# A change to a kernel

A Trainium2 kernel in raw Bass. Each change is traced through the code before it is run; then its result is given, and at the end why.

## The inputs

From the reference program:

~~~python
kernel_name = 'mk_lm_tower_d4_tok_ids256_r4_a9d2ee'
~~~

The reference program's inputs, by name, type and shape:

~~~text
x: int32 [16, 256]
L0_tok_emb: float32 [50257, 64]
L0_tok_W: float32 [64, 64, 9]
L0_tok_b: float32 [64]
L0_attn_Wq: float32 [64, 64]
L0_attn_Wkv: float32 [128, 64]
L0_attn_Wproj: float32 [64, 64]
L0_attn_bproj: float32 [64]
L0_ffn_route_id: int32 [64]
L0_ffn_Wi: float32 [128, 64]
L0_ffn_bi: float32 [128]
L0_ffn_Wr: float32 [2, 16, 128, 128]
L0_ffn_br: float32 [2, 16, 128]
L0_ffn_Ws: float32 [2, 1, 128, 128]
L0_ffn_bs: float32 [2, 1, 128]
L0_ffn_Wo: float32 [64, 128]
L0_ffn_bo: float32 [64]
L1_attn_Wq: float32 [64, 64]
L1_attn_bq: float32 [64]
L1_attn_Wk: float32 [64, 64]
L1_attn_bk: float32 [64]
L1_attn_Wv: float32 [64, 64]
L1_attn_bv: float32 [64]
L1_attn_Wl: float32 [64, 64]
L1_attn_bl: float32 [64]
L1_attn_gamma: float32 [64]
L1_attn_beta: float32 [64]
L1_ffn_gamma: float32 [64]
L1_ffn_beta: float32 [64]
L1_ffn_Wr: float32 [64, 8]
L1_ffn_br: float32 [8]
L1_ffn_W1: float32 [8, 64, 128]
L1_ffn_b1: float32 [8, 128]
L1_ffn_W2: float32 [8, 128, 64]
L1_ffn_b2: float32 [8, 64]
L2_attn_W_Q: float32 [256, 64]
L2_attn_W_K: float32 [64, 64]
L2_attn_W_V: float32 [64, 64]
L2_attn_wq: float32 [4, 64]
L2_attn_wk: float32 [64]
L2_attn_wv: float32 [64]
L2_attn_Wg0: float32 [64, 128]
L2_attn_bg0: float32 [64]
L2_attn_Wg1: float32 [64, 128]
L2_attn_bg1: float32 [64]
L2_attn_Wout: float32 [64, 128]
L2_attn_bout: float32 [64]
L2_ffn_router_w: float32 [8, 64]
L2_ffn_w1: float32 [8, 64, 64]
L2_ffn_b1: float32 [8, 64]
L2_ffn_w2: float32 [8, 64, 64]
L2_ffn_b2: float32 [8, 64]
L3_attn_h0: float32 [64, 64, 1]
L3_attn_numerators: float32 [2, 64, 64, 8]
L3_attn_denumerator: float32 [64, 64, 8]
L3_ffn_attention_mask: float32 [8, 1, 1, 1024]
L3_ffn_wr: float32 [64, 1]
L3_ffn_br: float32 [1]
L3_ffn_w1: float32 [64, 256]
L3_ffn_b1: float32 [256]
L3_ffn_w2: float32 [256, 64]
L3_ffn_b2: float32 [64]
~~~

## The kernel

This version passes the check below. Parts that the changes do not touch are left out, as marked.

~~~python
from contextlib import ExitStack
import concourse.bass as bass
from concourse import mybir
F32 = mybir.dt.float32
BF16 = mybir.dt.bfloat16
I32 = mybir.dt.int32
ALU = mybir.AluOpType
ACT = mybir.ActivationFunctionType
AX = mybir.AxisListType.X
P = 128
B, T, D = 16, 256, 64
CHUNKS = B // 2
U = T // P
G4 = 2 * U
CW = G4 * D
W = 4
ITERS = CHUNKS // W
# ... lines 18 to 23 left out
def bcast(ap, axis, n):
    ap = ap.unsqueeze(axis)
    shape = list(ap.shape)
    shape[axis] = n
    return ap.broadcast_to(shape)
def chunk_of(H, it, w):
    return H[:, bass.ds(it * (W * CW) + w * CW, CW)]
def groups(ap):
    return ap.rearrange("p (g f) -> p g f", f=D)
def diagonal(ap, n, step, width):
    out = ap[:, 0:n * width].rearrange("p (n k) -> p n k", k=width).copy()
    (part, row, col) = out.ap
# ... lines 36 to 42 left out
def staircase(engine, stages, depth, then=None):
    def one_round(it, ahead):
        for n in range(W - 1, W - 1 + depth):
            staircase_step(stages, it, n)
            if ahead and n >= depth:
                staircase_step(stages, it + 1, n - depth)
            if then:
                then(it, ahead, n)
# ... lines 51 to 55 left out
class NormBuffers:
    def __init__(self, nc, ctx, prefix):
        def buf(name, shape):
            return ctx.enter_context(nc.sbuf_tensor(f"{prefix}_{name}", shape, F32))
        n = W * G4
        self.st = buf("halves", [P, n, 6])
        self.gap, self.mean, self.var, self.rstd = (buf(x, [P, n]) for x in ("gap", "mean", "var", "rstd"))
        self.xc, self.xn = buf("xc", [P, W, G4, D]), buf("xn", [P, W, G4, D])
class Norm:
    def __init__(self, nc, prefix, buffers):
        self.S = semaphores(nc, prefix, NORM_SEMAPHORES)
        self.st, self.gap, self.mean, self.var, self.rstd, self.xc, self.xn = (
            buffers.st, buffers.gap, buffers.mean, buffers.var, buffers.rstd, buffers.xc, buffers.xn)
        self.prepared, self.centre_only = False, False
        self.gain, self.eps = 1.0, EPS
def norm_stats(nc, v, S, x_of, N, it):
    for w in range(W):
        for g in range(G4):
            ins = nc.vector.bn_stats(N.st[:, w * G4 + g, :], x_of(w)[:, g, :])
    ins.then_inc(S["norm_halves"], 1)
    v.wait_ge(S["norm_halves"], it + 1)
    mean_e, mean_o, m2_e, m2_o = (N.st[:, :, k] for k in (1, 4, 2, 5))
    nc.vector.tensor_tensor(N.gap[:], mean_e, mean_o, ALU.subtract).then_inc(S["norm_sums"], 1)
    nc.vector.tensor_tensor(N.mean[:], mean_e, mean_o, ALU.add).then_inc(S["norm_sums"], 1)
    nc.vector.tensor_tensor(N.var[:], m2_e, m2_o, ALU.add).then_inc(S["norm_sums"], 1)
    v.wait_ge(S["norm_sums"], it * 3 + 3)
    nc.vector.tensor_tensor(N.gap[:], N.gap[:], N.gap[:], ALU.mult).then_inc(S["norm_scaled"], 1)
    nc.vector.tensor_scalar(N.mean[:], N.mean[:], 0.5, None, ALU.mult).then_inc(S["norm_scaled"], 1)
    nc.vector.tensor_scalar(N.var[:], N.var[:], N.gain / D, N.eps, ALU.mult, ALU.add).then_inc(S["norm_scaled"], 1)
    v.wait_ge(S["norm_scaled"], it * 3 + 3)
    nc.vector.scalar_tensor_tensor(N.var[:], N.gap[:], N.gain * 0.25, N.var[:], ALU.mult, ALU.add).then_inc(S["norm_var"], 1)
def norm_rstd(nc, pool, S, C, N, it):
    pool.wait_ge(S["norm_var"], it + 1)
    nc.gpsimd.tensor_tensor(N.rstd[:], N.var[:], C.minus_half[:], ALU.pow).then_inc(S["norm_rstd"], 1)
def norm_centre(nc, v, S, x_of, N, xc):
    for w in range(W):
        nc.vector.tensor_tensor(xc[:, w], x_of(w), bcast(N.mean[:, w * G4:(w + 1) * G4], 2, D), ALU.subtract)\
            .then_inc(S["norm_centred"], 1)
def norm_apply(nc, v, S, x_of, N, xc, xn, it):
    norm_centre(nc, v, S, x_of, N, xc)
    for w in range(W):
        v.wait_ge(S["norm_centred"], it * W + w + 1)
        v.wait_ge(S["norm_rstd"], it + 1)
        nc.vector.tensor_tensor(xn[:, w], xc[:, w], bcast(N.rstd[:, w * G4:(w + 1) * G4], 2, D), ALU.mult)\
            .then_inc(S["normed"], 1)
def prepare_next(nc, v, H, C, stats, apply):
    N, x_of = C.next_norm, lambda w: groups(chunk_of(H, 0, w))
    N.prepared = True
# ... lines 104 to 113 left out
        S = semaphores(nc, "tok",
                        "ids windows_read winT_low winT_high winT_ps0 winT_ps1 winT2_low winT2_high "
                        "tailT yT_ps yT y_ps h_new")
        sb = lambda name, shape, dt=F32: ctx.enter_context(nc.sbuf_tensor(name, shape, dt))
        ids = sb("tok_ids", [P, CHUNKS * G4], I32)
        slots = W + 2
        slot = lambda it, w: it * W + w if w < slots - W else w - it * (slots - W)
# ... lines 121 to 212 left out
            def one_round(it, last):
                for w in range(W):
                    v.wait_ge(S["winT_ps0"], it * W + w + 1)
                    nc.vector.tensor_copy(winT[:, w, 0, :], PS[w][:, 0, :]).then_inc(S["winT_low"], 1)
                for w in range(W):
                    v.wait_ge(S["winT_ps1"], it * W + w + 1)
                    nc.vector.tensor_copy(winT[:, w, 2, :], PS[w][:, 0, :]).then_inc(S["winT2_low"], 1)
                if last:
                    prepare_next(nc, v, H, C, True, True)
                for w in range(W):
                    v.wait_ge(S["y_ps"], it * W + w + 1)
                    nc.vector.tensor_tensor(groups(chunk_of(H, it, w)), groups(PS[w][:, 0, 0:CW]),
                                            bcast(C["tok_b"], 1, G4), ALU.add).then_inc(S["h_new"], 1)
                v.wait_ge(S["h_new"], it * W + W)
# ... lines 227 to 231 left out
        S = semaphores(nc, "lin",
                        "ones qk_ps neg expneg qk ctx_ps cm attn_ps den inv aT proj_ps proj h_new xT_ps xT v_ps "
                        "v1")
        sb = lambda name, shape, dt=F32: ctx.enter_context(nc.sbuf_tensor("lin_" + name, shape, dt))
        N, xc, xn = C.norm, C.norm.xc, C.norm.xn
# ... lines 237 to 242 left out
        num = sb("num", [P, W, U * P])
        inv = sb("inv", [P, W, U * P])
        aT = sb("aT", [P, W, U, P])
        block = ctx.enter_context(nc.Block())
        hx = lambda it: (lambda w: groups(chunk_of(H, it, w)))
# ... lines 248 to 302 left out
                nc.vector.tensor_tensor(x, x, groups(num[:, w]), ALU.add).then_inc(S["h_new"], 1)
# ... lines 304 to 381 left out
SEGS = 2 * T // SEG
# ... lines 383 to 385 left out
        self.nc, self.dram = nc, dram
# ... lines 387 to 389 left out
        self.loaded = [ctx.enter_context(nc.semaphore(f"rff_loaded{c}")) for c in range(CHUNKS)]
        self.shared = ctx.enter_context(nc.sbuf_tensor("rff_shared", [P, 2 * HID], F32))
        self.bias = ctx.enter_context(nc.sbuf_tensor("rff_bias", [P, CHUNKS, 2, SEGS], F32))
# ... lines 393 to 413 left out
        S = semaphores(nc, "rff",
                        "h_new z0_ps z1_ps z0 z1 o_ps xT_ps xT hid_ps h0 h1 h2 oT_ps oT")
        sb = lambda name, shape, dt=F32: ctx.enter_context(nc.sbuf_tensor("rff_" + name, shape, dt))
        N, xc, xn = C.norm, C.norm.xc, C.norm.xn
        S.update(N.S)
        bias = C.experts.bias
# ... lines 420 to 424 left out
        hx = lambda it: (lambda w: groups(chunk_of(H, it, w)))
# ... lines 426 to 444 left out
            def normalise(it):
                norm_stats(nc, v, S, hx(it), N, it)
                norm_apply(nc, v, S, hx(it), N, xc, xn, it)
            def one_round(it, ahead):
                for l in range(2):
                    for w in range(W):
                        v.wait_ge(C.experts.added[it * W + w], 2)
                        v.wait_ge(S["z0_ps"] if l == 0 else S["z1_ps"], it * W + w + 1)
                        z = hT[l + 1][:, w].rearrange("p (j n) -> p j n", n=SEG)
                        nc.vector.tensor_tensor(z, PS[w][:, l, :].rearrange("p (j n) -> p j n", n=SEG),
                                                bcast(bias[:, it * W + w, l, :], 2, SEG), ALU.add)\
                            .then_inc(S["z0"] if l == 0 else S["z1"], 1)
                    if l == 0 and ahead:
                        normalise(it + 1)
                    elif l == 0:
                        prepare_next(nc, v, H, C, True, True)
                for w in range(W):
                    v.wait_ge(S["o_ps"], it * W + w + 1)
                    x = hx(it)(w)
                    nc.vector.tensor_tensor(x, x, groups(PS[w][:, 1, 0:CW]), ALU.add).then_inc(S["h_new"], 1)
                v.wait_ge(S["h_new"], it * W + W)
# ... lines 466 to 534 left out
def batchnorm_attention(nc, H, PS, C, dram):
    with ExitStack() as ctx:
        S = semaphores(nc, "bna",
                        "zeros h_plus_x bn_var bn_rstd v_ps v score_ps top bound probT_ps probT_low inv out_ps "
                        "scaled attn FT no_sum lower_sum halves aggregated sum1_ps sum1_moved sum2 sum2_ps spread_ps "
                        "bn_mean bn_gap bn_spread bn_gain centred y_ps h_new xT_ps xT qk_ps qk prob probT_high aT_ps aT attnT_ps y")
        sb = lambda name, shape, dt=F32: ctx.enter_context(nc.sbuf_tensor("bna_" + name, shape, dt))
        N, xc, xn = C.norm, C.norm.xc, C.norm.xn
# ... lines 543 to 548 left out
        inv = sb("inv", [P, W, 4])
# ... lines 550 to 559 left out
        both = sb("both", [P, 2])
        mean, var, gain = sb("bn_mean", [P, 1]), sb("bn_var", [P, 1]), sb("bn_gain", [P, 1])
        gap, shift = sb("bn_gap", [P, 1]), sb("bn_shift", [P, 1])
        block = ctx.enter_context(nc.Block())
        hx = lambda it: (lambda w: groups(chunk_of(H, it, w)))
# ... lines 565 to 673 left out
                nc.vector.tensor_tensor(H[:, at], H[:, at], PS[c % W][:, 1, 0:CW], ALU.add).then_inc(S["h_new"], 1)
# ... lines 675 to 718 left out
        def _(pe):
# ... lines 720 to 777 left out
            stages = [(6, turn_output), (5, output), (4, weigh_values), (3, turn_prob), (2, scores),
# ... lines 779 to 800 left out
PARTS = 3
# ... lines 802 to 808 left out
        self.logit, self.d, self.eq, self.first, self.rest, self.second, self.w = (
            sb("gate_" + x, wide) for x in ("logit", "d", "eq", "first", "rest", "second", "w"))
# ... lines 811 to 813 left out
        self.nc, self.v, self.S, self.t = nc, v, S, t
# ... lines 815 to 845 left out
        self.stats, self.apply, self.turn, self.copy, self.logits, self.gate, self.parts, self.expand = (
            stats, apply, turn, copy, logits, gate, parts, expand)
# ... lines 848 to 851 left out
def gelu_moe(nc, H, PS, C, dram, pre, hid, again):
# ... lines 853 to 855 left out
    with ExitStack() as ctx:
        S = semaphores(nc, pre,
                       "y_ps h_plus_x h_new gw_read yT b2_split b2 logit_ps exp gate parts parts_zero identb "
                       "gT_ps gT gelu gate_ps gw sel xT_ps xT hid_ps")
        sb = lambda name, shape, dt=F32: ctx.enter_context(nc.sbuf_tensor(f"{pre}_{name}", shape, dt))
        N, xc, xn = C.norm, C.norm.xc, C.norm.xn
# ... lines 862 to 865 left out
        rest = [sb(f"parts_rest{k}", [P, W * 2, U * E8]) for k in range(2)]
# ... lines 867 to 874 left out
        hx = lambda it: (lambda w: groups(chunk_of(H, it, w)))
        pair_of = lambda ap, pair: ap[:, pair * PAIR:(pair + 1) * PAIR]
        banks = [PS[k // 2][:, k % 2, :] for k in range(2 * W)]
# ... lines 878 to 888 left out
        def _(pool):
            nc.gpsimd.memset(parts[:], 0.0).then_inc(S["parts_zero"], 1)
            def add_x(it):
                for w in range(W):
                    pool.wait_ge(S["normed"], it * W + w + 1)
                    x = hx(it)(w)
                    nc.gpsimd.tensor_tensor(x, x, xn[:, w], ALU.add).then_inc(S["h_plus_x"], 1)
            for it in range(ITERS):
                if it or not N.prepared:
# ... lines 898 to 903 stand in the diff
            gating = Gating(nc, v, S, C["prio"], t)
            def gate_logits(it):
                v.wait_ge(S["logit_ps"], it + 1)
                gating.first(it, ahead_logits.rearrange("p (g e) -> p g e", e=E8), bcast(C[pre + "_br"], 1, W * G4))
# ... lines 908 to 910 left out
            def split(ready, n0, src, out, tmp):
                nc.vector.tensor_copy(out[0], src).then_inc(ready, 1)
                v.wait_ge(ready, n0 + 1)
                nc.vector.tensor_tensor(tmp[0][:], src, out[0], ALU.subtract).then_inc(ready, 1)
# ... lines 915 to 917 left out
                nc.vector.tensor_tensor(tmp[1][:], tmp[0][:], out[1], ALU.subtract).then_inc(ready, 1)
# ... lines 919 to 927 left out
            def ahead(it, i):
# ... lines 929 to 947 left out
                nc.vector.tensor_tensor(x, x, y_bank[pair % 2], ALU.add).then_inc(S["h_new"], 1)
            v.wait_ge(C.sem(pre), C.count(pre))
            split(S["b2_split"], 0, C[pre + "_b2"], [b2b[:, k, :] for k in range(PARTS)], b2r)
            nc.vector.tensor_copy(identb[:], C["ident"]).then_inc(S["identb"], 1)
# ... lines 952 to 982 left out
        def _(act):
            b1 = C[pre + "_b1"]
            def copy_x(it, k):
                act.wait_ge(S["xT_ps"], it * 2 + k + 1)
                out = pair_of(xT, it * 2 + k)
                if again:
                    ins = nc.scalar.activation(out, ahead_bank, ACT.Identity, bias=C[pre + "_beta"],
                                               scale=C[pre + "_gamma"])
# ... lines 991 to 1022 left out
        def _(pe):
            ident = C["ident"]
# ... lines 1025 to 1125 left out
WG = QG + KVG
ROPE = 16
# ... lines 1128 to 1130 left out
BLOCKS = T // BLK
# ... lines 1132 to 1135 left out
def ladder(stages, spacing, then=None):
# ... lines 1137 to 1142 left out
def window_attention(nc, H, PS, C, dram):
    with ExitStack() as ctx:
        S = semaphores(nc, "win",
                        "zeros kv_ms kv_rms ms rms roped v pv_ps0 pv_ps1 tables masks mixed_ps mixed squares kv_sums square_sums kv_rmsed rmsed "
                        "rope_terms qT_ps qT score_ps top shifted prob probT_ps probT inv O0 O1 "
                        "back_terms0 back_terms1 turned0 turned1 OT_ps OT y_ps biased h_new xT_ps xT kv_ps kv q_ps kT_ps kT")
        sb = lambda name, shape, dt=F32: ctx.enter_context(nc.sbuf_tensor("win_" + name, shape, dt))
        N, xc, xn = C.norm, C.norm.xc, C.norm.xn
# ... lines 1151 to 1153 left out
        sq = sb("sq", [P, 2, 2, WG * D])
# ... lines 1155 to 1167 left out
        inv = sb("inv", [P, 2, 2, BLOCKS])
# ... lines 1169 to 1180 left out
        x_of = lambda c: groups(H[:, c * CW:(c + 1) * CW])
        even, odd = slice(0, ROPE, 2), slice(1, ROPE, 2)
        rows = [slice(half * D, (half + 1) * D) for half in range(2)]
# ... lines 1184 to 1319 left out
            def normalise(c):
                w = c - W
                if w < 0:
                    return
                at = slice(w * G4, (w + 1) * G4)
                vec.wait_ge(S["xT_ps"], w + 1)
                nc.vector.tensor_tensor(xc[:, w], x_of(c), bcast(N.mean[:, at], 2, D), ALU.subtract)\
                    .then_inc(S["norm_centred"], 1)
                vec.wait_ge(S["norm_centred"], c + 1)
                vec.wait_ge(S["norm_rstd"], 2)
                nc.vector.tensor_tensor(xn[:, w], xc[:, w], bcast(N.rstd[:, at], 2, D), ALU.mult)\
                    .then_inc(S["normed"], 1)
# ... lines 1332 to 1345 left out
        def _(act):
# ... lines 1347 to 1365 left out
            def copy_qT(c):
                act.wait_ge(S["qT_ps"], c + 1)
                act.wait_ge(S["tables"], 3)
                for j in range(HEADS):
                    ins = nc.scalar.activation(
                        qT[:, c % 2, :, j, :].rearrange("p (u b) q -> p u b q", u=U),
                        PS[c % W][:, :, j * P:(j + 1) * P].rearrange("p u (b q) -> p u b q", q=BLK), ACT.Copy,
                        scale=wqk[:, j:j + 1])
# ... lines 1374 to 1390 left out
        def _(pe):
            ident = C["ident"]
# ... lines 1393 to 1508 left out
                    (198, turn_prob), (213, lambda c: weigh_values(c, 0)), (223, lambda c: weigh_values(c, 1)),
                    (243, turn_output), (260, output)], 57, then)
def gelu_moe_64(nc, H, PS, C, dram):
    gelu_moe(nc, H, PS, C, dram, "m2", 64, False)
ORDER = 8
# ... lines 1514 to 1602 stand in the diff
                                        signs, ALU.mult).then_inc(S["nyq"], 1)
            v.wait_ge(S["nyq"], 2)
            for a in range(2):
                nc.vector.tensor_reduce(nyq[:, a], nyq_terms[:, a], AX, ALU.add).then_inc(S["nyq"], 1)
            v.wait_ge(S["nyq"], 4)
            nc.vector.reciprocal(nyq[:, 1], nyq[:, 1]).then_inc(S["nyq"], 1)
# ... lines 1609 to 1667 stand in the diff
                    nc.vector.tensor_copy(prod[:, :, bass.ds(it * 64 + 16 * r, 8)],
                                          banks[2 * r].rearrange("p (l n) -> p n l", l=8)).then_inc(S["prod_even"], 1)
            with v.Fori(0, PAIRS // 8) as it:
                for r in range(4):
                    v.wait_ge(S["prodT_ps"], it * 4 + r + 1)
                    v.wait_ge(S["x1"], it * 4 + r + 1)
                    pt = banks[r].rearrange("p (m c t x n) -> p c x m t n", m=2, c=2, t=2, x=2)
                    dst = lambda c: Y[:, :, c, bass.ds(it * (8 * 2 * B) + r * (4 * B), 4 * B)]\
                        .rearrange("p t (m n) -> p m t n", m=2)
                    nc.vector.tensor_tensor(dst(0), pt[:, 0, 0], x1[:, r, :, 1], ALU.subtract)
                    nc.vector.tensor_tensor(dst(1), pt[:, 1, 0], x1[:, r, :, 0], ALU.add).then_inc(S["Y"], 1)
            hv = H[:].rearrange("p (c u h f) -> p u h c f", c=CHUNKS, u=U, h=2)
            for k in range(2 * U):
                u, nh = k // 2, k % 2
                v.wait_ge(S["out_ps"], k + 1)
                x = hv[:, u, :, :, nh * PAIRS:(nh + 1) * PAIRS]
                nc.vector.tensor_tensor(x, x, banks[4 + k].rearrange("p (j h c) -> p h c j", h=2, c=CHUNKS), ALU.add)\
                    .then_inc(S["h_new"], 1)
# ... lines 1686 to 1724 stand in the diff
                    nc.scalar.copy(prod[:, :, bass.ds(it * 64 + 16 * r + 8, 8)],
                                   banks[2 * r + 1].rearrange("p (l n) -> p n l", l=8)).then_inc(S["prod_odd"], 1)
            with act.Fori(0, PAIRS // 8) as it:
                for r in range(4):
                    act.wait_ge(S["prodT_ps"], it * 4 + r + 1)
                    nc.scalar.copy(x1[:, r].rearrange("p m c t n -> p (m c) t n"),
                                   banks[r].rearrange("p (mc t x n) -> p x mc t n", t=2, x=2, n=2 * B)[:, 1])\
                        .then_inc(S["x1"], 1)
                act.wait_ge(S["Y"], it * 4 + 4)
# ... lines 1734 to 1792 stand in the diff
                    g = l // 8
                    pe.wait_ge(S["prod_odd"] if g % 2 else S["prod_even"], (g - 8) // 2 + 1)
                cols = slice(l % 8 * D, (l % 8 + 1) * D)
                for tile in range(2):
# ... lines 1797 to 1804 left out
                if l % 8 == 7:
                    ins.then_inc(S["prod_ps"], 1)
            pe.wait_ge(S["prod_even"], LT // 16)
            pe.wait_ge(S["prod_odd"], LT // 16)
            for g in range(PAIRS // 2):
                if g >= 4:
                    pe.wait_ge(S["Y"], g - 3)
# ... lines 1812 to 1826 left out
def depth_ffn(nc, H, PS, C, dram):
    with ExitStack() as ctx:
# ... lines 1829 to 1832 left out
        N, xc, xn = C.norm, C.norm.xc, C.norm.xn
# ... lines 1834 to 1840 left out
        scale = sb("scale", [P, W, 2 * U])
# ... lines 1842 to 1845 left out
        hx = lambda it: (lambda w: groups(chunk_of(H, it, w)))
# ... lines 1847 to 1870 left out
        def _(v):
            v.wait_ge(C.sem("dep"), C.count("dep"))
            before = C["dep_before"].rearrange("p (u n) -> p u n", u=U)
            def one_round(it, ahead):
# ... lines 1875 to 1952 left out
            def one_round(it, first):
                for w in range(W):
                    pe.wait_ge(S["normed"], it * W + w + 1)
                    for u in range(U):
                        ins = nc.tensor.transpose(PS[w][:, 0, u * P:(u + 1) * P],
                                                  xn[:, w, 2 * u:2 * u + 2, :].rearrange("p g f -> p (g f)"), ident)
                    ins.then_inc(S["xT_ps"], 1)
                for w in range(W):
                    pe.wait_ge(S["xT"], it * W + w + 1)
                    if not first:
                        pe.wait_ge(S["ys"], (it - 1) * W + w + 1)
                    for half in range(2):
                        ins = nc.tensor.matmul(PS[w][:, 1, half * T:(half + 1) * T], wr[:, half, :], xT[:, w],
                                               start=True, stop=True)
                    ins.then_inc(S["wb_ps"], 1)
                for w in range(W):
                    for s in range(SLABS):
                        if s == 1:
                            pe.wait_ge(S["wb"], it * W + w + 1)
                        for half in range(2):
                            ins = nc.tensor.matmul(PS[w][:, s, half * T:(half + 1) * T], w1[:, s, half, :], xT[:, w],
                                                   start=True, stop=True)
                        ins.then_inc(S["hid0_ps"] if s == 0 else S["hid1_ps"], 1)
                for w in range(W):
                    pe.wait_ge(S["hid0"], it * W + w + 1)
                    pe.wait_ge(S["hid1"], it * W + w + 1)
                    for half in range(2):
                        for s in range(SLABS):
                            ins = nc.tensor.matmul(PS[w][half * D:(half + 1) * D, 0, 0:T], w2[:, s, :],
                                                   hid[:, w, s, half * T:(half + 1) * T], start=(s == 0),
                                                   stop=(s == SLABS - 1))
                    ins.then_inc(S["yT_ps"], 1)
                for w in range(W):
                    pe.wait_ge(C.sem("base"), C.count("base"))
                    pe.wait_ge(S["yT"], it * W + w + 1)
                    for u in range(U):
                        at = slice(u * P, (u + 1) * P)
                        ins = nc.tensor.transpose(PS[w][:, 1, at], yT[:, w, at], ident)
                    ins.then_inc(S["y_ps"], 1)
# ... lines 1992 to 1994 left out
def lay_out(np, x):
# ... lines 1996 to 2007 left out
    def rows(b):
        return np.repeat(b.reshape(1, -1), P, axis=0)
# ... lines 2010 to 2036 left out
    def lanes(a):
        pad = np.zeros((D - PW, a.shape[1]), f32)
        return np.concatenate([np.tile(a, (PARTS, 1)), pad] * 2)
# ... lines 2040 to 2044 left out
    ):
        c = groups_[pre] = {}
        slabs = E8 * hid // P
        cols = w1.transpose(1, 0, 2).reshape(D, slabs, P)
# ... lines 2049 to 2062 left out
    cos, sin = (np.repeat(fn(angle).astype(f32), 2, axis=1) for fn in (np.cos, np.sin))
# ... lines 2064 to 2087 left out
    for j in range(HEADS):
        part = x[f"L2_attn_Wg{j // 2}"][:, (j % 2) * D:(j % 2 + 1) * D]
# ... lines 2090 to 2098 left out
    slot = np.arange(LT)
# ... lines 2100 to 2102 left out
    forward = np.stack([np.cos(turn), -np.sin(turn)], axis=2)
    forward[:, 0, 1, 0] = (-1.0) ** time
    inverse = np.stack([np.cos(turn), -np.sin(turn)], axis=2) * (2.0 / (2 * T))
    inverse[:, 0, 0, 0] = 1.0 / (2 * T)
    inverse[:, 0, 1, 0] = (-1.0) ** time / (2 * T)
    c["rat_dft"] = forward.reshape(U, P, -1).transpose(1, 0, 2).reshape(P, -1).astype(f32)
# ... lines 2109 to 2120 stand in the diff
    c["rat_h0"] = pairs(x["L3_attn_h0"].reshape(D, D, 1))
    c["rat_signs"] = rows((-1.0) ** np.arange(TAPS)).astype(f32)
    c = groups_["dep"] = {}
    c["dep_w1"] = np.concatenate([each(x["L3_ffn_w1"][:, s * P:(s + 1) * P]) for s in range(SLABS)], axis=1)
    c["dep_wr"] = each(np.repeat(x["L3_ffn_wr"], P, axis=1))
# ... lines 2126 to 2131 left out
    arrays, layout = {}, {}
    for group, columns in groups_.items():
        at, where = 0, {}
# ... lines 2135 to 2145 left out
    arrays["emb"] = np.concatenate([emb[:1]] * (KS // 2) + [emb] + [emb[-1:]] * (KS // 2))
    weights = x["L0_ffn_Wr"].transpose(1, 3, 0, 2).reshape(EXPERTS * P, 2 * HID)
    biases = x["L0_ffn_br"].transpose(1, 2, 0).reshape(EXPERTS * P, 2)
    arrays["routed"] = np.concatenate([weights, biases], axis=1)
    route = x["L0_ffn_route_id"].astype(np.int32).reshape(2, CHUNKS, SEGS // 2)
# ... lines 2151 to 2159 stand in the diff
    def __init__(self, nc, ctx, layout, dram):
# ... lines 2161 to 2168 stand in the diff
                    self.tensors[group], self.rest[group] = shared[:, 0:n], shared[:, n:]
        for group, (width, _) in layout.items():
            if group not in SLOT:
                self.tensors[group] = ctx.enter_context(nc.sbuf_tensor(f"w_{group}", [P, width], F32))[:]
            self.sems[group] = ctx.enter_context(nc.semaphore(f"loaded_{group}"))
    def load(self, sp, group):
        sp.dma_start(self.tensors[group], self.dram["w_" + group]).then_inc(self.sems[group], 16)
    def __getitem__(self, name):
        for group, (_, columns) in self.where.items():
            if name in columns:
                at, width = columns[name]
# ... lines 2180 to 2185 left out
def tower(nc, dram, layout, out):
    with ExitStack() as ctx:
        H = ctx.enter_context(nc.sbuf_tensor("H", [P, CHUNKS * CW], F32))
# ... lines 2189 to 2201 left out
        stages = [
# ... lines 2203 to 2206 left out
            gelu_moe_128,
            window_attention,
            gelu_moe_64,
            rational_convolution,
            depth_ffn,
# ... lines 2212 to 2218 stand in the diff
            if stage is gelu_moe_64:
                coefficients_ctx = ctx.enter_context(ExitStack())
                C.coefficients = Coefficients(nc, coefficients_ctx, dram)
            if stage is token_convolution:
                experts_ctx = ctx.enter_context(ExitStack())
# ... lines 2224 to 2232 left out
def kernel(**inputs):
# ... lines 2234 to 2236 left out
    arrays, layout = lay_out(np, inputs)
    nc = bacc.Bacc("TRN2", target_bir_lowering=False, num_devices=1)
    dram = {}
    for name, a in arrays.items():
        dram[name] = nc.dram_tensor("in_" + name, a.shape, mybir.dt.from_np(a.dtype), kind="ExternalInput").ap()
# ... lines 2242 to 2245 left out
~~~

## The check

Each version is built for the chip and then run in the instruction-level simulator with its race detector on. The run must end, and the outputs must be finite and agree with the reference within bounds. A version can fail by a data race, a semaphore race, a deadlock, NaN or inf, wrong values, a read of memory that it has not written, or a refusal by the build. The simulator fills memory that was never written with NaN and refuses most reads of bytes that still belong to an earlier tile. The race detector takes semaphore waits and drains, with what follows from them, as order. Queue order serves between TensorE's matmuls and transposes, except in the row-tile case below; on another engine it does not order a compute instruction's write after an earlier compute instruction's read, whatever the distance. It also counts as data races, when nothing orders them, two engines on one PSUM bank and 32-partition quadrant, reads included; two matmuls from different row tiles of one tiling mode into one bank and quadrant; and two Pool instructions in which different Q7 cores both read or both write the same 16 partitions, the cores being counted from each operand's start partition. A wait on an engine's compute instruction covers its earlier compute instructions. Most reads of SBUF or PSUM bytes last written under another tensor's name are refused, padding included.

## Change 1, to the kernel above

~~~diff
--- before.py
+++ after.py
@@ -898,6 +898,8 @@
                     norm_rstd(nc, pool, S, C, N, it)
                 if not again:
                     add_x(it)
+            if not again:
+                C.coefficients.multiply(nc, pool)
             prepare_next_rstd(nc, pool, C)
         @block.vector
         def _(v):
@@ -1514,89 +1516,69 @@
 TAPS = ORDER + 1
 LT = T // 2
 PAIRS = D // 2
-STEP = 256
+STEP = 512
 STEPS = D * D // STEP
-RSTEPS = STEPS // ITERS
-AHEAD_STEP = 4
-assert RSTEPS == 2 * W
 class Coefficients:
     def __init__(self, nc, ctx, dram):
         self.dram = dram
         self.hf = ctx.enter_context(nc.sbuf_tensor("rat_hf", [P, 2 * LT * 2 * PAIRS], F32))
-        self.den, self.num = self.hf[:, 0:D * D], self.hf[:, D * D:2 * D * D]
+        self.left, self.right = self.hf[:, 0:D * D], self.hf[:, D * D:2 * D * D]
         self.loaded = ctx.enter_context(nc.semaphore("rat_coefficients_loaded"))
+        self.multiplied = ctx.enter_context(nc.semaphore("rat_coefficients_multiplied"))
     def load(self, sp):
-        sp.dma_start(self.den, self.dram["rat_den"]).then_inc(self.loaded, 16)
-        sp.dma_start(self.num, self.dram["rat_num"]).then_inc(self.loaded, 16)
+        sp.dma_start(self.left, self.dram["rat_left"]).then_inc(self.loaded, 16)
+        sp.dma_start(self.right, self.dram["rat_right"]).then_inc(self.loaded, 16)
+    def multiply(self, nc, pool):
+        pool.wait_ge(self.loaded, 32)
+        for k in range(4):
+            cols = slice(k * D * D // 4, (k + 1) * D * D // 4)
+            nc.gpsimd.tensor_tensor(self.left[:, cols], self.left[:, cols], self.right[:, cols], ALU.mult)\
+                .then_inc(self.multiplied, 1)
 def rational_convolution(nc, H, PS, C, dram):
     with ExitStack() as ctx:
         S = semaphores(nc, "rat",
-                        "xf_zero nyqT ht ht_row zeros sq inv q terms sums nyq coef coef_ps xf_ps hf_ps hf_even "
-                        "hf_odd ends prod_ps prod_even prodT_ps x1 Y out_ps h_new nyq_ps xf prod_odd")
+                        "zeros q_ps coef_ps inv ht xf_ps xf nyq nyq_done hf_ps bias hf_re hf_im ends prod_ps prod_even "
+                        "prod_odd prodT_ps x1 Y out_ps h_new")
         sb = lambda name, shape, dt=F32: ctx.enter_context(nc.sbuf_tensor("rat_" + name, shape, dt))
-        N, xc = C.norm, C.norm.xc
+        N, xc, xn = C.norm, C.norm.xc, C.norm.xn
         S.update(N.S)
-        xd = C.rest["dep"][:, 0:2 * W * CW].rearrange("p (w g a f) -> p w g a f", w=W, g=G4, a=2)
         ht = sb("ht", [P, 2, D * D])
         prod = ht[:].rearrange("p c n -> p (c n)").rearrange("p (n l) -> p n l", l=LT)
         xf = sb("xf", [P, 2, LT, 2, 2, B])
         hf = C.coefficients.hf
         resp = hf[:].rearrange("p (t l c m) -> p t l c m", t=2, l=LT, c=2)
-        at = [2 * D * D]
-        def part(n):
-            at[0] += n
-            return hf[:, at[0] - n:at[0]]
-        den, num = C.coefficients.den, C.coefficients.num
-        dens, sq, direct, cross, sums = (part(2 * 2 * STEP).rearrange("p (s c n) -> p s c n", s=2, c=2) for _ in range(5))
-        q, inv = (part(2 * STEP).rearrange("p (s n) -> p s n", s=2) for _ in range(2))
-        nyq_terms = part(2 * PAIRS * TAPS).rearrange("p (a m k) -> p a m k", a=2, m=PAIRS)
+        pairs = C.coefficients.left
+        inv = hf[:, 2 * D * D:2 * D * D + 2 * STEP].rearrange("p (s n) -> p s n", s=2)
+        nyq_terms = hf[:, 2 * D * D + 2 * STEP:2 * D * D + 2 * STEP + 2 * PAIRS * TAPS]\
+            .rearrange("p (a m k) -> p a m k", a=2, m=PAIRS)
         Y = hf[:, 0:4 * D * B].rearrange("p (t c n) -> p t c n", t=2, c=2)
         x1 = hf[:, 4 * D * B:4 * D * B + 2 * 4 * P].rearrange("p (s m c t n) -> p s m c t n", s=4, m=2, c=2, t=2)
         ends = sb("ends", [P, 2, 2, PAIRS])
         nyq = sb("nyq", [P, 2, PAIRS])
-        nyqT = N.xn[0:PAIRS, 0, 0:2, :].rearrange("p g f -> p (g f)")
+        level = sb("level", [P, PAIRS])
+        bias = sb("bias", [P, PAIRS])
         banks = [PS[k // 2][:, k % 2, :] for k in range(2 * W)]
         block = ctx.enter_context(nc.Block())
-        hx = lambda it: (lambda w: groups(chunk_of(H, it, w)))
+        x_of = lambda c: groups(H[:, c * CW:(c + 1) * CW])
         @block.sync
         def _(sp):
             C.load(sp, "dep")
-            sp.wait_ge(S["nyqT"], 1)
-            half = PAIRS // ITERS
-            for r in range(ITERS):
-                sp.wait_ge(S["ht"], (r + 1) * RSTEPS)
-                sp.dma_start(ht[0:1, 1, r * half * P:(r + 1) * half * P].rearrange("o (m q) -> o m q", q=P),
-                             nyqT[r * half:(r + 1) * half, :]).then_inc(S["ht_row"], 16)
-                sp.wait_ge(S["ht_row"], 16 * (r + 1))
         @block.gpsimd
         def _(pool):
-            nc.gpsimd.memset(xf[:, 0], 0.0).then_inc(S["zeros"], 1)
-            nc.gpsimd.memset(ends[:], 0.0).then_inc(S["zeros"], 1)
-            def one_round(it, ahead):
-                for s in range(RSTEPS):
-                    k = s % 2
-                    pool.wait_ge(S["sq"], it * RSTEPS + s + 1)
-                    if s >= 2:
-                        pool.wait_ge(S["inv"], it * RSTEPS + s - 1)
-                    nc.gpsimd.tensor_tensor(q[:, k], sq[:, k, 0], sq[:, k, 1], ALU.add).then_inc(S["q"], 1)
-                    pool.wait_ge(S["terms"], it * RSTEPS + s + 1)
-                    if s >= 2:
-                        pool.wait_ge(S["ht"], it * RSTEPS + s - 1)
-                    nc.gpsimd.tensor_tensor(sums[:, k, 0], direct[:, k, 0], direct[:, k, 1], ALU.add)
-                    nc.gpsimd.tensor_tensor(sums[:, k, 1], cross[:, k, 0], cross[:, k, 1], ALU.subtract)\
-                        .then_inc(S["sums"], 1)
-                    if ahead and s == AHEAD_STEP:
-                        norm_rstd(nc, pool, S, C, N, it + 1)
-                pool.wait_ge(S["inv"], it * RSTEPS + RSTEPS)
-                pool.wait_ge(S["ht"], it * RSTEPS + RSTEPS)
             if not N.prepared:
                 norm_rstd(nc, pool, S, C, N, 0)
-            with pool.Fori(0, ITERS - 1) as it:
-                one_round(it, True)
-            one_round(ITERS - 1, False)
+            nc.gpsimd.memset(ends[:], 0.0).then_inc(S["zeros"], 1)
+            nc.gpsimd.memset(xf[0:D, :, :, :, 1, :].rearrange("p t l x b -> p (t l x) b"), 0.0).then_inc(S["zeros"], 1)
+            norm_rstd(nc, pool, S, C, N, 1)
+            pool.wait_ge(S["norm_rstd"], 2)
+            nc.gpsimd.memset(xf[D:P, :, :, :, 0, :].rearrange("p t l x b -> p (t l x) b"), 0.0).then_inc(S["zeros"], 1)
+            pool.wait_ge(S["zeros"], 3)
         @block.vector
         def _(v):
             v.wait_ge(C.sem("rat"), C.count("rat"))
+            if not N.prepared:
+                norm_stats(nc, v, S, x_of, N, 0)
+                norm_apply(nc, v, S, x_of, N, xc, xn, 0)
             signs = bcast(C["rat_signs"], 1, PAIRS)
             for a in range(2):
                 nc.vector.tensor_tensor(nyq_terms[:, a], C[("rat_b", "rat_a")[a]].rearrange("p (m k) -> p m k", k=TAPS),
@@ -1609,59 +1591,46 @@
             v.wait_ge(S["nyq"], 5)
             nc.vector.tensor_tensor(nyq[:, 0], nyq[:, 0], nyq[:, 1], ALU.mult).then_inc(S["nyq"], 1)
             v.wait_ge(S["nyq"], 6)
-            nc.vector.tensor_tensor(nyq[:, 0], nyq[:, 0], C["rat_h0"], ALU.add).then_inc(S["nyq"], 1)
-            v.wait_ge(C.coefficients.loaded, 32)
-            nc.vector.tensor_tensor(num[0:TAPS, :], num[0:TAPS, :], den[0:TAPS, :], ALU.mult).then_inc(S["coef"], 1)
-            def finish(it, s):
+            v.wait_ge(S["zeros"], 1)
+            nc.vector.scalar_tensor_tensor(level[:], nyq[:, 0], 1.0 / T, C["rat_h0"], ALU.mult, ALU.add)\
+                .then_inc(S["nyq_done"], 1)
+            nc.vector.tensor_tensor(ends[:, 1, 0, :], nyq[:, 0], C["rat_h0"], ALU.add).then_inc(S["ends"], 1)
+            def ratio(s):
                 k = s % 2
-                v.wait_ge(S["inv"], it * RSTEPS + s + 1)
-                v.wait_ge(S["sums"], it * RSTEPS + s + 1)
-                nc.vector.tensor_tensor(ht[:, :, bass.ds(it * (RSTEPS * STEP) + s * STEP, STEP)], sums[:, k],
-                                        bcast(inv[:, k], 1, 2), ALU.mult).then_inc(S["ht"], 1)
-            def centre(it):
-                norm_stats(nc, v, S, hx(it), N, it)
-                norm_centre(nc, v, S, hx(it), N, xc)
-            def one_round(it, ahead):
-                for w in range(W):
-                    v.wait_ge(S["norm_centred"], it * W + w + 1)
-                    v.wait_ge(S["norm_rstd"], it + 1)
-                    nc.vector.tensor_tensor(xd[:, w], bcast(xc[:, w], 2, 2),
-                                            N.rstd[:, w * G4:(w + 1) * G4].unsqueeze(2).unsqueeze(3)
-                                            .broadcast_to([P, G4, 2, D]), ALU.mult).then_inc(S["normed"], 1)
-                for s in range(RSTEPS):
-                    k = s % 2
-                    n, d = PS[k][:, 0, :].rearrange("p (c n) -> p c n", c=2), dens[:, k]
-                    v.wait_ge(S["coef_ps"], it * RSTEPS + s + 1)
-                    v.wait_ge(S["sq"], it * RSTEPS + s + 1)
-                    if s >= 2:
-                        v.wait_ge(S["sums"], it * RSTEPS + s - 1)
-                    nc.vector.tensor_tensor(direct[:, k], n, d, ALU.mult)
-                    nc.vector.tensor_tensor(cross[:, k, 0], n[:, 1], d[:, 0], ALU.mult)
-                    nc.vector.tensor_tensor(cross[:, k, 1], n[:, 0], d[:, 1], ALU.mult).then_inc(S["terms"], 1)
-                    if s:
-                        finish(it, s - 1)
-                    if ahead and s == AHEAD_STEP:
-                        centre(it + 1)
-                    v.wait_ge(S["q"], it * RSTEPS + s + 1)
-                    nc.vector.reciprocal(inv[:, k], q[:, k]).then_inc(S["inv"], 1)
-                finish(it, RSTEPS - 1)
-                v.wait_ge(S["xf_ps"], it * RSTEPS + RSTEPS)
-            if not N.prepared:
-                centre(0)
-            with v.Fori(0, ITERS - 1) as it:
-                one_round(it, True)
-            one_round(ITERS - 1, False)
-            v.wait_ge(S["zeros"], 2)
-            with v.Fori(0, PAIRS // 8) as it:
-                for r in range(4):
-                    v.wait_ge(S["hf_ps"], it * 8 + 2 * r + 1)
-                    dst = resp[:, :, :, :, bass.ds(it * 8 + 2 * r, 1)].rearrange("p t l c o -> p t c (l o)")
-                    nc.vector.tensor_copy(dst, banks[2 * r].rearrange("p (t c l) -> p t c l", t=2, c=2))\
-                        .then_inc(S["hf_even"], 1)
-            v.wait_ge(S["hf_even"], PAIRS // 2)
-            v.wait_ge(S["hf_odd"], PAIRS // 2)
-            for c in range(2):
-                nc.vector.tensor_copy(ends[:, c, 0, :], resp[:, 0, 0, c, :]).then_inc(S["ends"], 1)
+                v.wait_ge(S["q_ps"], s + 1)
+                nc.vector.reciprocal(inv[:, k], banks[4 + k]).then_inc(S["inv"], 1)
+                v.wait_ge(S["coef_ps"], s + 1)
+                v.wait_ge(S["inv"], s + 1)
+                nc.vector.tensor_tensor(ht[:, :, s * STEP:(s + 1) * STEP], PS[k][:], bcast(inv[:, k], 1, 2), ALU.mult)\
+                    .then_inc(S["ht"], 1)
+            def normalise(c):
+                w = c - W
+                at = slice(w * G4, (w + 1) * G4)
+                v.wait_ge(S["xf_ps"], w + 1)
+                nc.vector.tensor_tensor(xc[:, w], x_of(c), bcast(N.mean[:, at], 2, D), ALU.subtract)\
+                    .then_inc(S["norm_centred"], 1)
+                v.wait_ge(S["norm_centred"], c + 1)
+                v.wait_ge(S["norm_rstd"], 2)
+                nc.vector.tensor_tensor(xn[:, w], xc[:, w], bcast(N.rstd[:, at], 2, D), ALU.mult)\
+                    .then_inc(S["normed"], 1)
+            for s in range(STEPS):
+                ratio(s)
+                if s == 0:
+                    norm_stats(nc, v, S, lambda w: x_of(W + w), N, 1)
+                if 2 <= s < 2 + W:
+                    normalise(s + 2)
+            bend = C["rat_bend"]
+            v.wait_ge(S["nyq_done"], 1)
+            for m in range(PAIRS):
+                bank = banks[m % 8]
+                v.wait_ge(S["hf_ps"], m + 1)
+                nc.vector.tensor_tensor(bias[:, m:m + 1], bank[:, LT:LT + 1], level[:, m:m + 1], ALU.add)\
+                    .then_inc(S["bias"], 1)
+                nc.vector.tensor_copy(resp[:, 0, 1:, 1, m], bank[:, LT + 1:2 * LT])
+                nc.vector.scalar_tensor_tensor(resp[:, 1, :, 1, m], bend, nyq[:, 0, m:m + 1], bank[:, 0:LT], ALU.mult,
+                                               ALU.add).then_inc(S["hf_im"], 1)
+            v.wait_ge(S["hf_re"], PAIRS)
+            nc.vector.tensor_copy(ends[:, 0, 0, :], resp[:, 0, 0, 0, :]).then_inc(S["ends"], 1)
             with v.Fori(0, LT // 8 // 8) as it:
                 for r in range(4):
                     v.wait_ge(S["prod_ps"], it * 8 + 2 * r + 1)
@@ -1686,39 +1655,23 @@
         @block.scalar
         def _(act):
             act.wait_ge(C.sem("rat"), C.count("rat"))
-            act.wait_ge(S["nyq_ps"], 1)
-            nc.scalar.copy(nyqT[:], banks[4][0:PAIRS, 0:P]).then_inc(S["nyqT"], 1)
-            for k in range(LT // 8):
-                nc.scalar.activation(xf[:, 1, k * 8:(k + 1) * 8].rearrange("p l x j b -> p (l x j b)"),
-                                     C["rat_back"][:, 0:8 * D], ACT.Copy, scale=0.0).then_inc(S["xf_zero"], 1)
-            act.wait_ge(S["xf_zero"], LT // 8)
-            act.wait_ge(S["zeros"], 2)
-            with act.Fori(0, ITERS) as it:
-                for s in range(RSTEPS):
-                    k = s % 2
-                    act.wait_ge(S["coef_ps"], it * RSTEPS + s + 1)
-                    if s >= 2:
-                        act.wait_ge(S["q"], it * RSTEPS + s - 1)
-                        act.wait_ge(S["terms"], it * RSTEPS + s - 1)
-                    nc.scalar.copy(dens[:, k].rearrange("p c n -> p (c n)"), PS[k][:, 1, :])
-                    nc.scalar.activation(sq[:, k].rearrange("p c n -> p (c n)"), PS[k][:, 1, :], ACT.Square)\
-                        .then_inc(S["sq"], 1)
-                    act.wait_ge(S["xf_ps"], it * RSTEPS + s + 1)
-                    w, half = s // 2, s % 2
+            for c in range(CHUNKS):
+                act.wait_ge(S["xf_ps"], c + 1)
+                for half in range(2):
                     for j2 in range(2):
-                        rows = slice(j2 * D, (j2 + 1) * D)
-                        dst = xf[rows, :, :, :, j2, bass.ds(it * W + w + CHUNKS * half, 1)]\
-                            .rearrange("p t l x o -> p t x (l o)")
-                        ins = nc.scalar.copy(dst, banks[4 + s % 4][rows, :].rearrange("p (t x l) -> p t x l", t=2, x=2))
-                    ins.then_inc(S["xf"], 1)
-                act.wait_ge(S["q"], it * RSTEPS + RSTEPS)
-                act.wait_ge(S["terms"], it * RSTEPS + RSTEPS)
-            with act.Fori(0, PAIRS // 8) as it:
-                for r in range(4):
-                    act.wait_ge(S["hf_ps"], it * 8 + 2 * r + 2)
-                    dst = resp[:, :, :, :, bass.ds(it * 8 + 2 * r + 1, 1)].rearrange("p t l c o -> p t c (l o)")
-                    nc.scalar.copy(dst, banks[2 * r + 1].rearrange("p (t c l) -> p t c l", t=2, c=2))\
-                        .then_inc(S["hf_odd"], 1)
+                        dst = xf[j2 * D:(j2 + 1) * D, :, :, :, j2, c + CHUNKS * half].rearrange("p t l x -> p t x l")
+                        ins = nc.scalar.copy(dst, banks[6 + c % 2][half * D:(half + 1) * D, :]
+                                             .rearrange("p (t x l) -> p t x l", t=2, x=2))
+                ins.then_inc(S["xf"], 1)
+            act.wait_ge(S["ht"], STEPS)
+            for m in range(PAIRS):
+                bank = banks[m % 8]
+                act.wait_ge(S["hf_ps"], m + 1)
+                nc.scalar.activation(resp[:, 0, :, 0, m], bank[:, 2 * LT:3 * LT], ACT.Identity,
+                                     bias=C["rat_h0"][:, m:m + 1])
+                act.wait_ge(S["bias"], m + 1)
+                nc.scalar.activation(resp[:, 1, :, 0, m], bank[:, 3 * LT:4 * LT], ACT.Identity, bias=bias[:, m:m + 1])\
+                    .then_inc(S["hf_re"], 1)
             with act.Fori(0, LT // 8 // 8) as it:
                 for r in range(4):
                     act.wait_ge(S["prod_ps"], it * 8 + 2 * r + 2)
@@ -1734,59 +1687,49 @@
         @block.tensor
         def _(pe):
             ident = C["ident"]
-            dft9 = C["rat_dft9"].rearrange("p (c l) -> p c l", c=2)
+            spectrum = C["rat_spectrum"].rearrange("p (c l) -> p c l", c=3)
             dft = C["rat_dft"].rearrange("p (u n) -> p u n", u=U)
-            odd = C["rat_odd"].rearrange("p (c n) -> p c n", c=2)
+            sine, cosine = C["rat_sine"], C["rat_cosine"]
             back = C["rat_back"].rearrange("p (t c u n) -> p t c u n", t=2, c=2, u=U)
             pe.wait_ge(C.sem("base"), C.count("base"))
             pe.wait_ge(C.sem("rat"), C.count("rat"))
-            pe.wait_ge(S["nyq"], 7)
-            nc.tensor.transpose(banks[4][0:PAIRS, 0:P], nyq[:, 0], ident).then_inc(S["nyq_ps"], 1)
-            pe.wait_ge(S["coef"], 1)
-            pe.wait_ge(S["nyqT"], 1)
-            with pe.Fori(0, ITERS) as it:
-                for s in range(RSTEPS):
-                    k = s % 2
-                    if s >= 2:
-                        pe.wait_ge(S["terms"], it * RSTEPS + s - 1)
-                        pe.wait_ge(S["sq"], it * RSTEPS + s - 1)
-                    cols = bass.ds(it * (RSTEPS * STEP) + s * STEP, STEP)
-                    for c in range(2):
-                        nc.tensor.matmul(PS[k][:, 0, c * STEP:(c + 1) * STEP], dft9[:, c, :], num[:, cols],
-                                         start=True, stop=True)
-                    for c in range(2):
-                        ins = nc.tensor.matmul(PS[k][:, 1, c * STEP:(c + 1) * STEP], dft9[:, c, :], den[:, cols],
-                                               start=True, stop=True)
-                    ins.then_inc(S["coef_ps"], 1)
-                    w, half = s // 2, s % 2
-                    pe.wait_ge(S["normed"], it * W + w + 1)
-                    if s >= 4:
-                        pe.wait_ge(S["xf"], it * RSTEPS + s - 3)
-                    for u in range(U):
-                        ins = nc.tensor.matmul(banks[4 + s % 4], xd[:, w, 2 * u + half].rearrange("p a f -> p (a f)"),
-                                               dft[:, u, :], start=(u == 0), stop=(u == U - 1))
-                    ins.then_inc(S["xf_ps"], 1)
-                pe.wait_ge(S["terms"], it * RSTEPS + RSTEPS)
-                pe.wait_ge(S["sq"], it * RSTEPS + RSTEPS)
-                pe.wait_ge(S["xf"], it * RSTEPS + RSTEPS)
+            pe.wait_ge(C.coefficients.multiplied, 4)
+            def coefficients(s):
+                k = s % 2
+                if s >= 2:
+                    pe.wait_ge(S["ht"], s - 1)
+                cols = pairs[:, s * STEP:(s + 1) * STEP]
+                nc.tensor.matmul(banks[4 + k], spectrum[:, 2], cols, start=True, stop=True).then_inc(S["q_ps"], 1)
+                nc.tensor.matmul(PS[k][:, 0, :], spectrum[:, 0], cols, start=True, stop=True)
+                nc.tensor.matmul(PS[k][:, 1, :], spectrum[:, 1], cols, start=True, stop=True).then_inc(S["coef_ps"], 1)
+            def forward(c):
+                pe.wait_ge(S["normed"], c + 1)
+                if c >= 2:
+                    pe.wait_ge(S["xf"], c - 1)
+                for u in range(U):
+                    ins = nc.tensor.matmul(banks[6 + c % 2],
+                                           xn[:, c % W, 2 * u:2 * u + 2, :].rearrange("p g f -> p (g f)"), dft[:, u, :],
+                                           start=(u == 0), stop=(u == U - 1))
+                ins.then_inc(S["xf_ps"], 1)
+            for s in range(STEPS):
+                coefficients(s)
+                forward(s)
             pe.wait_ge(S["ht"], STEPS)
-            pe.wait_ge(S["ht_row"], 16)
-            pe.wait_ge(S["xf"], STEPS)
+            pe.wait_ge(S["xf"], CHUNKS)
             for m in range(PAIRS):
-                if m == PAIRS // 2:
-                    pe.wait_ge(S["ht_row"], 32)
                 if m >= 8:
-                    pe.wait_ge(S["hf_odd"] if m % 2 else S["hf_even"], (m - 8) // 2 + 1)
+                    pe.wait_ge(S["hf_re"], m - 7)
+                    pe.wait_ge(S["hf_im"], m - 7)
                 bank = banks[m % 8]
-                part_of = [ht[:, c, m * P:(m + 1) * P] for c in range(2)]
-                for c in range(2):
-                    nc.tensor.transpose(bank[:, c * LT:(c + 1) * LT], part_of[c], ident)
-                for c in range(2):
-                    ins = nc.tensor.matmul(bank[:, 2 * LT:], part_of[c], odd[:, c, :], start=(c == 0), stop=(c == 1))
-                ins.then_inc(S["hf_ps"], 1)
-            pe.wait_ge(S["hf_even"], PAIRS // 2)
-            pe.wait_ge(S["hf_odd"], PAIRS // 2)
+                re, im = (ht[:, c, m * P:(m + 1) * P] for c in range(2))
+                nc.tensor.transpose(bank[:, 2 * LT:3 * LT], re, ident)
+                nc.tensor.transpose(bank[:, LT:2 * LT], im, ident)
+                nc.tensor.matmul(bank[:, 3 * LT:4 * LT], im, sine, start=True, stop=True)
+                nc.tensor.matmul(bank[:, 0:LT + 1], re, cosine, start=True, stop=True).then_inc(S["hf_ps"], 1)
+            pe.wait_ge(S["hf_re"], PAIRS)
+            pe.wait_ge(S["hf_im"], PAIRS)
             pe.wait_ge(S["ends"], 2)
+            pe.wait_ge(S["zeros"], 3)
             for l in range(LT):
                 bank = banks[l // 8 % 8]
                 if l % 8 == 0 and l >= 64:
@@ -2109,12 +2052,18 @@
     c["rat_back"] = inverse.reshape(U, P, 2, 2, LT).transpose(4, 2, 3, 0, 1).reshape(P, -1).astype(f32)
     half_inverse = 2 * inverse[:, 0]
     odd = np.einsum("tcl,tdk->lcdk", half_inverse, forward[:, 1])
-    c["rat_odd"] = odd.reshape(P, -1).astype(f32)
-    taps_ = np.cos(2 * dt * np.arange(TAPS)[:, None] * slot), -np.sin(2 * dt * np.arange(TAPS)[:, None] * slot)
-    dft9 = np.concatenate(taps_, axis=1).astype(f32)
-    c["rat_dft9"] = np.concatenate([dft9, dft9])
+    c["rat_sine"] = np.concatenate([np.zeros((1, LT)), odd[1:, 1, 0]]).astype(f32)
+    c["rat_cosine"] = np.concatenate([odd[:, 0, 1], odd[:, 0, 0, :1]], axis=1).astype(f32)
+    c["rat_bend"] = rows(odd[0, 1, 1]).astype(f32)
     den = np.concatenate([np.ones((D, D, 1), f32), x["L3_attn_denumerator"]], axis=2)
     num = np.concatenate([np.zeros((D, D, 1), f32), x["L3_attn_numerators"][0]], axis=2)
+    crossed = [(j, k) for j in range(1, TAPS) for k in range(TAPS)]
+    squared = [(j, k) for j in range(TAPS) for k in range(j, TAPS)]
+    lag = np.array([j - k for j, k in crossed + squared])[:, None] * (2 * dt * slot)[None, :]
+    is_crossed = (np.arange(len(lag)) < len(crossed))[:, None]
+    twice = np.array([1.0] * len(crossed) + [1.0 if j == k else 2.0 for j, k in squared])[:, None]
+    c["rat_spectrum"] = np.concatenate([np.where(is_crossed, np.cos(lag), 0), np.where(is_crossed, -np.sin(lag), 0),
+                                        np.where(is_crossed, 0, twice * np.cos(lag))], axis=1).astype(f32)
     def pairs(a):
         return a.reshape(D, PAIRS, 2, -1).transpose(2, 0, 1, 3).reshape(P, -1)
     c["rat_a"], c["rat_b"] = pairs(den), pairs(num)
@@ -2151,9 +2100,9 @@
     arrays["route"] = np.ascontiguousarray(route.transpose(1, 0, 2).reshape(1, -1))
     coef = lambda a: a.transpose(2, 1, 0).reshape(a.shape[2], D * D)
     rows128 = lambda a: np.concatenate([a, np.zeros((P - a.shape[0], a.shape[1]), f32)])
-    arrays["rat_den"] = rows128(coef(den))
-    h0 = np.repeat(x["L3_attn_h0"].reshape(D, D, 1), TAPS, axis=2)
-    arrays["rat_num"] = rows128(np.concatenate([coef(h0), coef(num)]))
+    taps_num, taps_den = coef(num), coef(den)
+    arrays["rat_left"] = rows128(np.concatenate([taps_num[[j for j, _ in crossed]], taps_den[[j for j, _ in squared]]]))
+    arrays["rat_right"] = rows128(taps_den[[k for _, k in crossed + squared]])
     return arrays, layout
 SLOT = {"m1": 0, "m2": 0, "dep": 0, "early": 1, "win": 1, "rat": 1}
 class Packed:
@@ -2161,8 +2110,6 @@
         self.where, self.dram, self.tensors, self.rest, self.sems = layout, dram, {}, {}, {}
         for slot in (0, 1):
             width = max(n for g, (n, _) in layout.items() if SLOT.get(g) == slot)
-            if slot == SLOT["dep"]:
-                width = max(width, layout["dep"][0] + 2 * W * CW)
             shared = ctx.enter_context(nc.sbuf_tensor(f"w_slot{slot}", [P, width], F32))
             for group, (n, _) in layout.items():
                 if SLOT.get(group) == slot:
@@ -2212,7 +2159,6 @@
         ]
         shared = NormBuffers(nc, ctx, "norm")
         norms = [Norm(nc, f"norm{k}", shared) for k in range(len(stages))]
-        norms[stages.index(rational_convolution)].centre_only = True
         twice = norms[stages.index(gelu_moe_128)]
         twice.gain, twice.eps = 1.0 + EPS, EPS * EPS
         for stage in stages:
~~~

### Trace

1. The diff in order.
- Pool part of `gelu_moe`: adds `C.coefficients.multiply` when `not again`.
- `Coefficients`: `den`/`num` become `left`/`right`, with a new semaphore `multiplied`; STEP goes to 512, so STEPS = 8.
- `rational_convolution` setup: a new semaphore list, `xd`, `dens`, `sq` and similar go, `level` and `bias` come, `inv` and `nyq_terms` move inside `hf`.
- Sync: the row DMA is gone. Pool: three memsets and a second `norm_rstd`.
- Vector: `ratio`, `normalise`, and a per-pair loop over `banks[m % 8]`.
- Scalar: `xf` copies from banks 6 and 7, then a per-pair loop over `banks[m % 8]`.
- TensorE: `coefficients`, `forward`, and four products per pair in one bank.
- Host: `rat_spectrum`, `rat_sine`, `rat_cosine`, `rat_bend`, `rat_left`, `rat_right`. The slot widening and `centre_only` go.

2. `multiply`: do its bytes exist? `pool.wait_ge(self.loaded, 32)` asks for both full DMA increments. The four slices are 0:1024, 1024:2048, 2048:3072 and 3072:4096, which are disjoint. Each is an SBUF fp32 multiply, legal on Pool. `multiplied` reaches 4, and TensorE waits for 4. The call to `load` stands in lines left out; no printed line moves it.

3. `hf` offsets. It is 2·128·2·32 = 16384 wide. `left` is 0:4096, `right` 4096:8192, `inv` 8192:9216, `nyq_terms` 9216:9792. `resp` overlays all of it. Can a `resp` write reach `inv` or `left` too early? TensorE raises `hf_ps` only after `pe.wait_ge(S["ht"], STEPS)`, and both writers wait on `hf_ps`. Every `ratio` and every coefficient matmul is over by then. This closes.

4. Host shapes. `crossed` has 8·9 = 72 entries and `squared` 45, together 117 rows. `rows128` fills left and right to 128. `rat_spectrum` has 117 rows; the packing lines are left out, but the old `rat_dft9` had 18 rows and was multiplied over all partitions, so short arrays are filled there.

The algebra of the odd bins: for an odd q, the sum over t in 0..T-1 of cos(πqt/T) is 1. Hence `odd[l,0,0,k]` does not depend on k, so one column of `rat_cosine` is enough, and `odd[l,1,1,k]` vanishes for l > 0, leaving only `rat_bend`. The Nyquist term on the real part is nyq/T, which `level` adds together with h0. The values agree.

5. Forward pass. s = 0: q goes to bank 4, the numerators to PS[0]; s = 1 to bank 5 and PS[1]; s = 2 waits `ht` ≥ 1; s = 7 waits `ht` ≥ 6. `forward(c)` uses bank 6 or 7, and c = 2 waits `xf` ≥ 1. Vector reads banks 4 and 5 after `q_ps`, and PS[k] after `coef_ps`. Only Scalar reads banks 6 and 7. No bank is shared here by two unordered engines.

6. Does it deadlock? `forward(4)` needs `normed` ≥ 5, given by `normalise(4)` in Vector's trip s = 2. That trip needs `xf_ps` ≥ 1 and `norm_rstd` ≥ 2. Pool's second `norm_rstd` needs `norm_var` ≥ 2, which `norm_stats(..., 1)` gives in trip s = 0. In the last such trip, s = 5, chunk 7 needs `xf_ps` ≥ 4. Every need points backwards, so the chain runs, taking the first four chunks as prepared by the preceding stage.

7. Pool memsets. The one on `xf[D:P]` starts at partition 64, so core 0 would take partitions that core 4 wrote in `ends`. `pool.wait_ge(S["norm_rstd"], 2)` stands before it and covers the earlier Pool instructions. Scalar writes `xf` rows 0:64 at j = 0 and rows 64:128 at j = 1, the complement of the memsets. Closed.

8. Inside a pair bank, TensorE writes real transpose 256:384, imaginary transpose 128:256, sine product 384:512, then cosine product 0:129. The last overwrites column 128, the imaginary l = 0 slot. TensorE queue order serves for that. Vector takes column 128 for `bias` and copies from 129 on; `ends[:, 1, 0, :]` takes the Nyquist value instead.

9. Who reads that bank, and when? For m = 0, Scalar does `act.wait_ge(S["hf_ps"], m + 1)` and then `nc.scalar.activation(resp[:, 0, :, 0, m], bank[:, 2 * LT:3 * LT], ...)`. Vector does `v.wait_ge(S["hf_ps"], m + 1)` and then `nc.vector.tensor_tensor(bias[:, m:m + 1], bank[:, LT:LT + 1], ...)`. Both start on `hf_ps` = 1, both read bank 0, all 128 partitions.

Is there a line between them? Scalar's `act.wait_ge(S["bias"], m + 1)` stands after its first activation, so it orders only the second activation behind the bias read. Vector waits on nothing from Scalar until `hf_re` ≥ PAIRS after the loop.

10. The second activation against Vector's next two instructions: `tensor_copy` from `bank[:, LT + 1:2 * LT]` and the `scalar_tensor_tensor` on `bank[:, 0:LT]` follow the `bias` increment with no wait for Scalar, while Scalar reads `bank[:, 3 * LT:4 * LT]` after `bias`. These are unordered too. At m = 9 TensorE waits for `hf_re` ≥ 2 and `hf_im` ≥ 2, which orders only the refill of the bank. The last trip, m = 31 on bank 7, has the same shape.

The Trainium skill's page on PSUM says that ScalarE and VectorE reading one bank and quadrant together raises a collision, even at disjoint columns. The removed code gave even banks to Vector and odd banks to Scalar, and that separation has gone.

11. Weighing: the loads, algebra, offsets and waits of the forward pass close. The two readers of one bank are unordered on every pair, and the race detector counts two engines on one bank and quadrant, reads included. The expected first failure is a data race on the PSUM bank, at m = 0 of the response loop.

Verdict before the run: it fails with a data race (chance of passing: 4 in 100).

### Result

The version failed with a data race.

~~~text
PsumBankConflict: PSUM bank conflict (core 0): Activation READ(PS0) and the earlier DVE READ(PS0) both use PSUM bank 0, partitions 0-31, and nothing orders them: the earlier instruction is DVE instruction #1051 and engine Activation is only synchronized with DVE instructions through #1048.
Prior Instruction I-6776 : DVE TensorScalarPtr out=[dt.float32@rat_hf_set+8224:[[16384, 128], [64, 128]]] in=[dt.float32@w_slot1_set+2305:[[3434, 128], [1, 128]], dt.float32@rat_nyq_set:[[64, 128], [1, 1]], dt.float32@PS0_set:[[1024, 128], [1, 128]]] op0=AluOpType.mult reverse0=False op1=AluOpType.add reverse1=False apply_transpose=False is_tensor_scalar_addr=False is_scalar_tensor_tensor=True is_tensor_tensor_scan=False negate_second_output=False  update:S[rat_hf_im]++1
Current Instruction I-7086 : ACT Activation wait:S[rat_hf_ps]>=1 out=[dt.float32@rat_hf_set:[[16384, 128], [64, 128]]] in=[dt.float32@PS0_set+256:[[1024, 128], [1, 128]], dt.float32@w_slot1_set+3393:[[3434, 128], [1, 1]], 1, 0] func=ActivationFunctionType.Identity 
~~~

## Trying a fix

Steps 9 and 10 found this fault. The message's PS0 read by I-7086, at offset 256 after `rat_hf_ps` ≥ 1, is Scalar's first activation for m = 0; I-6776 (#1051) is Vector's `scalar_tensor_tensor`, whose increment of `hf_im` Scalar never awaits. Scalar must start on a bank only after that increment.

~~~diff
--- before.py
+++ after.py
@@ -1668,4 +1668,5 @@
                 bank = banks[m % 8]
                 act.wait_ge(S["hf_ps"], m + 1)
+                act.wait_ge(S["hf_im"], m + 1)
                 nc.scalar.activation(resp[:, 0, :, 0, m], bank[:, 2 * LT:3 * LT], ACT.Identity,
                                      bias=C["rat_h0"][:, m:m + 1])
~~~

`hf_im` ≥ m + 1 covers all three Vector reads of pair m, so both activations follow them, and TensorE still waits for both readers before refilling. Vector waits for no `hf_re` inside its loop, and TensorE, before it raises `hf_ps` for a pair m ≥ 8, asks only for `hf_re` and `hf_im` through pair m − 8, so no cycle arises; Vector may work on a later pair in another bank. The wait for `bias` becomes redundant but harmless. What remains is anything the first fault hid: response values, the unwritten `resp` entry at l = 0 that `ends` should replace, and left-out lines. Chance of passing: 87 in 100.

The patched version passed the check.

The pass confirms that waiting for `hf_im` before both activations removes the bank fault, and that the values the fault hid agree in the simulator; the patched version was not run on a chip. The patch cures the fault and gives up Scalar's overlap with Vector within a pair. The cause's "Scalar must start on a bank only after that increment" is too strict: separate banks for the two readers would serve too.

## Why change 1 failed

The deciding rule is in the check and in the Trainium skill's PSUM page: two engines must not use one bank and quadrant with nothing to order them, reads and disjoint columns included. Before the change, `hf_even` and `hf_odd` stood for separate sets of banks, so neither reader needed to wait for the other.

A chip can return wrong values here: the page measured ScalarE read against VectorE read, run so that the two streams overlap, raising the error on every execute, and it found that colliding readers mostly get wrong data.

The trace in hindsight. Step 9 decided it, with step 10. The first activation is the one step 9 picks, but its Vector partner in the message is the `scalar_tensor_tensor` of step 10, not the `bias` read quoted in step 9; step 10 called Vector's later reads unordered, though against the second activation. All these pairs stand open in the failing code.

Step 8 is true but lists only part of Vector's reads; step 10 adds the read of columns 0:128, which is the one in the message.

Step 4 rested on left-out packing lines, and step 2 on a left-out call to `load`. The patched version keeps those parts unchanged and passes, so their doubts are settled for the simulator.

To carry over. When a change lets two engines use one PSUM bank and quadrant, check each pair of their accesses for an order between them, whether by a direct wait or through another engine, reads against reads included; disjoint columns do not separate them, but a different bank or quadrant does.
